# A change to a kernel

A Trainium2 kernel in raw Bass. Each change is traced through the code before it is run; then its result is given, and at the end why.

## The inputs

From the reference program:

~~~python
kernel_name = 'mk_macaron_d1_jaxref_r8_966d9e'
~~~

The reference program's inputs, by name, type and shape:

~~~text
L0_attn_hidden_states: float32 [16, 256, 128]
L0_attn_Wq: float32 [128, 128]
L0_attn_Wk: float32 [128, 128]
L0_attn_Wv: float32 [128, 128]
L0_attn_Wb: float32 [128, 4]
L0_attn_conv_q_w: float32 [128, 4]
L0_attn_conv_k_w: float32 [128, 4]
L0_attn_conv_v_w: float32 [128, 4]
L0_attn_ms_w3: float32 [128, 3]
L0_attn_ms_w15: float32 [128, 15]
L0_attn_ms_w31: float32 [128, 31]
L0_attn_kernel_mix_w: float32 [96, 32]
L0_attn_channel_mixer_w: float32 [128, 128]
L0_attn_fusion_w1: float32 [140, 256]
L0_attn_fusion_b1: float32 [256]
L0_attn_fusion_w2: float32 [256, 12]
L0_attn_fusion_b2: float32 [12]
L0_attn_o_norm_w: float32 [32]
L0_attn_Wo: float32 [128, 128]
L0_ffn_gate_w: float32 [8, 128]
L0_ffn_wi_gate: float32 [8, 512, 128]
L0_ffn_wi_up: float32 [8, 512, 128]
L0_ffn_wo: float32 [8, 128, 512]
~~~

## The kernel

This version passes the check below. Parts that the changes do not touch are left out, as marked.

~~~python
from contextlib import ExitStack
import numpy as np
import concourse.bass as bass
from concourse import mybir
F32 = mybir.dt.float32
F32R = mybir.dt.float32r
BF16 = mybir.dt.bfloat16
U32 = mybir.dt.uint32
ALU = mybir.AluOpType
ACT = mybir.ActivationFunctionType
AX = mybir.AxisListType
P = 128
BATCH, SEQ, D = 16, 256, 128
H, DH = 4, 32
CHUNK = 32
# ... lines 16 to 19 left out
NCH = SEQ // CHUNK
# ... lines 21 to 36 left out
SEQS = GRP * P // SEQ
HALVES = 2
HCH = NCH // HALVES
NH = NCH * H
# ... lines 41 to 43 left out
NGRP = NT // GRP
# ... lines 45 to 87 left out
def bc(ap, shape):
    return ap.to_broadcast(list(shape))
# ... lines 90 to 92 left out
    def sb(self, name, shape, dt=F32):
        return self.ctx.enter_context(self.nc.sbuf_tensor(name, list(shape), dt))
    def ps(self, name, shape, dt=F32):
        return self.ctx.enter_context(self.nc.psum_tensor(name, list(shape), dt))
    def sem(self, name):
        return self.ctx.enter_context(self.nc.semaphore(name))
class Raw:
# ... lines 100 to 110 left out
        self.part = m.sb("part", [P, NEAR + 3, D])
# ... lines 112 to 132 left out
    def folding(self, pool, k, folded):
# ... lines 134 to 198 left out
        pool.tensor_tensor(near[:, 0:3, :], near[:, 0:3, :], self.part[:, NEAR:, DH:D], ALU.add).then_inc(folded, 1)
# ... lines 200 to 214 left out
class Steps:
    def __init__(self, eng, sem, base=0):
        self.eng, self.sem, self.base, self.n = eng, sem, base, 0
    def done(self, ins):
        self.n += 1
        ins.then_inc(self.sem, 1)
        self.eng.wait_ge(self.sem, self.base + self.n)
# ... lines 222 to 238 left out
def mark_spots(dve, link, k, g, base, lane, by_lane, by_base, spots, marked):
# ... lines 240 to 244 left out
    dve.tensor_tensor(spots[:, :, 1, :], by_base,
                      bc(k.spots[:, S_TILE + g * GRP:S_TILE + (g + 1) * GRP].unsqueeze(2), [P, GRP, NL]),
# ... lines 247 to 256 left out
def route(nc, io, keep, raw):
    k = keep
    with ExitStack() as ctx:
        m = Memory(nc, ctx)
        sem = lambda s: m.sem("r1_" + s)
        sb = lambda s, shape, dt=F32: m.sb("r1_" + s, shape, dt)
# ... lines 263 to 323 left out
        def _(dve):
            steps = Steps(dve, chain)
            link = steps.done
# ... lines 327 to 337 left out
            def factor(g):
                dve.wait_ge(rooted, g + 1)
                link(dve.reciprocal(rstd[:, own(g)], std[:, own(g)]))
# ... lines 341 to 351 left out
            def one_hot(g):
                dve.wait_ge(ranked, g + 1)
                link(dve.tensor_tensor(
                    hot[:], bc(k.const[:, C_IOTA:C_IOTA + E].unsqueeze(1).unsqueeze(1), [P, GRP, TOPK, E]),
                    bc(index[:, :, 0:TOPK].unsqueeze(3), [P, GRP, TOPK, E]), ALU.is_equal))
# ... lines 357 to 372 left out
            def mark(g):
# ... lines 374 to 376 left out
                behind(dve, listed, g)
                mark_spots(dve, link, k, g, base[:], lane[:], by_lane[:], by_base[:], spots[:], marked)
            dve.memset(warm[:], 0.0).then_inc(warmed, 1)
            for i, eps in enumerate((LN_EPS, L2_EPS, RMS_EPS)):
# ... lines 381 to 422 left out
            dve.tensor_tensor(k.inv[:], found[:], plist[:, NL:2 * NL], ALU.add).then_inc(indexed, 1)
# ... lines 424 to 427 left out
            link(dve.reciprocal(share[:, :, 0], gap[:]))
# ... lines 429 to 431 left out
        def _(act):
# ... lines 433 to 441 left out
            def keep(g):
                for n in range(2):
                    act.wait_ge(turned, g * 2 + n + 1)
                    act.activation(xT[:, n * 512:n * 512 + 512], ptr[:, n, :], ACT.Copy).then_inc(evac, 1)
# ... lines 446 to 462 left out
        def _(pe):
            def turn(g):
                pe.wait_ge(xgot[g], 16)
                for n in range(2):
                    behind(pe, evac, 2 * g + n - 1 if g else 0)
# ... lines 468 to 471 left out
            def score(g):
# ... lines 473 to 475 left out
                behind(pe, ranked, g - 1)
# ... lines 477 to 479 left out
            def count(g):
                pe.wait_ge(counted, g + 1)
                flat = hot[:].rearrange("p a b c -> p a (b c)")
                pe.matmul(ppos[:, 0:GRP * TOPK * E], k.upper[:], flat, start=True, stop=False)
                for j in range(GRP - 1):
                    pe.matmul(ppos[:, (j + 1) * TOPK * E:GRP * TOPK * E], k.ones[:],
                              bc(flat[:, j:j + 1, :], [P, GRP - 1 - j, TOPK * E]), start=False, stop=False)
                pe.matmul(ppos[:, 0:GRP * TOPK * E], k.ones[:], bc(seen[g % 2][:], [P, GRP, TOPK * E]),
# ... lines 488 to 524 left out
            pe.wait_ge(mgot, 16 * H)
# ... lines 526 to 545 left out
def keep_clock(pe, k, bank, count):
    ident = k.const[:, C_ID:C_ID + P].bitcast(BF16)
    for _ in range(count):
        pe.matmul(bank[:, 0:2 * P], ident[:, 0:P], ident, start=True, stop=True)
def clear_part(sp, table, n, blank, done):
    flat = table.rearrange("(p r) d -> p (r d)", p=P)
    step = blank.shape[1]
    end = min((n + 1) * step, flat.shape[1])
    sp.dma_start(flat[:, n * step:end], blank[:, 0:end - n * step]).then_inc(done, 16)
def clear(sp, table, parts, blank, done):
    flat = table.rearrange("(p r) d -> p (r d)", p=P)
    size = flat.shape[1] // parts
    for n in range(parts):
        sp.dma_start(flat[:, n * size:(n + 1) * size], blank[:, 0:size]).then_inc(done, 16)
def load_expert(sp, io, w, e, got):
    sp.dma_start(w[:].rearrange("p a b -> p (a b)"), io.wexp[bass.ds(e * P, P), :]).then_inc(got, 16)
def experts(nc, io, keep, name, raw=None, spent=None):
    k = keep
    with ExitStack() as ctx:
        m = Memory(nc, ctx)
        sem = lambda s: m.sem(f"{name}_{s}")
        sb = lambda s, shape, dt=F32: m.sb(f"{name}_{s}", shape, dt)
# ... lines 568 to 578 left out
        pt, po = m.ps(f"{name}_pt", [P, 2, 512]), m.ps(f"{name}_po", [P, 2, 512])
# ... lines 580 to 626 left out
        def down_bank(tile):
            return po[:, tile % 2, 0:P]
# ... lines 629 to 696 left out
        def _(pe):
            def turn(q, part):
# ... lines 699 to 702 left out
                behind(pe, xsplit, 2 * q - 1 + part if q else 0)
# ... lines 704 to 712 left out
            def down(tile):
                q, s = divmod(tile, CT)
                par = q % 2
                if s == 0:
                    pe.wait_ge(hidden, NB * q + (NB if q < LAST else FT))
                    behind(pe, dgot[par], 16 * (q // 2))
                if q == LAST and s == 2:
                    pe.wait_ge(hidden, NB * q + NB)
                behind(pe, rready, tile - 1)
# ... lines 722 to 725 left out
            def gate_up(q, n):
                par = q % 2
                c, f = divmod(n, FT)
                behind(pe, hidden, NB * q + n - 1)
                cols = slice(c * HALF, c * HALF + HALF)
                fs = slice(f * P, f * P + P)
                for i, bank in enumerate((pg, pu)):
                    out = bank[n % 2][:, 0:HALF]
# ... lines 734 to 758 left out
        def _(act):
            def high_rows(q, part):
                act.wait_ge(turned, 2 * q + part + 1)
                cols = slice(FIRST_PART, CAP) if part else slice(0, FIRST_PART)
                act.activation(xhi[q % 2][:, cols], pt[:, part, 0:cols.stop - cols.start], ACT.Copy).then_inc(evac, 1)
            def high(q, i):
# ... lines 765 to 767 left out
                act.activation(whi[par][:, i, :], w[par][:, i, :], ACT.Copy).then_inc(rounded, 1)
# ... lines 769 to 843 left out
        def _(pool):
# ... lines 845 to 863 left out
            if raw:
# ... lines 865 to 877 left out
                assert sent == NT
# ... lines 879 to 899 left out
def behind(eng, sem, value):
    if value > 0:
        eng.wait_ge(sem, value)
def substitute(eng, link, nmat, inv, prod, first, last):
    for j in range(first, last):
        shape = [P, CHUNK - 1 - j, j + 1]
        part = prod[:, 0:shape[1] * shape[2]].rearrange("p (i c) -> p i c", i=shape[1])
        factor = nmat[:, j, j + 1:CHUNK].unsqueeze(2)
        link(eng.tensor_tensor(part, bc(inv[:, j:j + 1, 0:j + 1], shape), bc(factor, shape), ALU.mult))
        rest = inv[:, j + 1:CHUNK, 0:j + 1]
        link(eng.tensor_tensor(rest, rest, part, ALU.add))
def attention(nc, io, keep, spent):
    k = keep
    UNITS, TURNS, TERMS = 6, 8, 3
    QUARTERS, QN = 4, NCH // 4
# ... lines 915 to 917 left out
    Z_APART, Z_STACKED, Z_NEAR = 0, 1, 2
    strip = lambda i: slice(i * CHUNK, i * CHUNK + CHUNK)
    with ExitStack() as ctx:
        m = Memory(nc, ctx)
        sem = lambda s: m.sem("a_" + s)
        sb = lambda s, shape, dt=F32: m.sb("a_" + s, shape, dt)
        second = k.w[:].rearrange("p a b -> p (a b)")[:, 0:GRP * D].rearrange("p (j d) -> p j d", d=D)
        stat, mv = sb("stat", [P, GRP, 6]), sb("mv", [P, GRP, 2])
        std, rstd = sb("std", [P, GRP]), sb("rstd", [P, GRP])
        xhi, xlo = ([sb(f"x{n}{i}", [P, SEQS, XW], F32R) for i in range(2)] for n in ("hi", "lo"))
        kq = sb("kq", [P, 3, NCH, SEQS, CHUNK])
# ... lines 929 to 944 stand in the diff
        at_first = lambda begin, shape: k.first_rows[:, begin:begin + int(np.prod(shape))]
        z = [at_first(0, (NCH, SEQS, CHUNK)).rearrange("p (n s c) -> p n s c", n=NCH, s=SEQS)] \
            + [sb(f"z{i}", [P, NCH, SEQS, CHUNK])[:] for i in (1, 2)]
# ... lines 948 to 955 left out
        lg = [sb(f"lg{i}", [P, HCH * H, 3]) for i in range(2)]
        top, oss, ors = sb("ltop", [P, HCH * H]), sb("oss", [P, HCH * H]), sb("ors", [P, HCH * H])
# ... lines 958 to 971 left out
        pp = m.ps("a_pp", [P, 3, 512])
        po = m.ps("a_po", [P, 2, 512])
        pc = m.ps("a_pc", [P, 512])
        pread, pstate = pc[:, 0:P], pc[:, P:2 * P]
        oback = (pp[:, 1, :], pp[:, 2, :])
        mixback = (pp[:, 1, :], pc[:])
        chain, subchain = sem("chain"), sem("subchain")
# ... lines 979 to 982 left out
        projected, bprojected, silued, tanhed, squared, sumsq, measured = (
            sem(n) for n in ("projected", "bprojected", "silued", "tanhed", "squared", "sumsq", "measured"))
        ksquared, ksummed, krooted = (sem(n) for n in ("ksquared", "ksummed", "krooted"))
# ... lines 986 to 993 stand in the diff
        meaned, meanturned, meankept, meanlow, hidden, gelued = (
            sem(n) for n in ("meaned", "meanturned", "meankept", "meanlow", "hidden", "gelued"))
        gated, lowered, powered, mixed, sqd, summed, orooted = (
            sem(n) for n in ("gated", "lowered", "powered", "mixed", "sqd", "summed", "orooted"))
        scaled, oturned, okept, done, added = (sem(n) for n in ("scaled", "oturned", "okept", "done", "added"))
# ... lines 999 to 1001 left out
            sem(n) for n in ("gapped", "rpowered", "counted", "placed", "posread", "slotted"))
        shared, rfactored = sem("shared"), sem("rfactored")
        ranked, aside = sem("ranked"), sem("aside")
# ... lines 1005 to 1010 stand in the diff
            rows = io.token.rearrange("(n p) d -> p n d", p=P)
            sp.dma_start(second, rows[:, 0:GRP, :]).then_inc(loaded[0], 16)
            sp.wait_ge(loaded[0], 16)
# ... lines 1014 to 1019 left out
            sp.dma_start(io.out[NTOK:, :].rearrange("(n p) d -> p n d", p=P), bc(k.const[:, 0:D].unsqueeze(1), [P, 2 * CT, D])).then_inc(k.written, 16)
# ... lines 1021 to 1024 left out
            for a in range(NGRP):
# ... lines 1026 to 1031 left out
                for half in range(HALVES):
                    behind(sp, zdone, 6 * a + 3 * half - 1)
                    for done, part, stack in ((vhigh, vhi, shi), (vlow, vlo, slo)):
                        sp.wait_ge(done, 2 * a + 2)
                        for r in range(ROWS):
                            at = LAGS - 1 - NEAR - r + half * P
                            sp.dma_start(stack[r * DH:r * DH + DH, :, :].bitcast(F32),
                                         part[0:DH, :, at:at + P].bitcast(F32)).then_inc(shifted, 16)
# ... lines 1040 to 1044 left out
        def _(pool):
            def fetch(a, first=0, last=GRP):
                behind(pool, combined, a)
                for j in range(first, last):
                    gather(pool, io.rows, k.slot[:, a * GRP + j, 0:1], second[:, j, :], k.fetched)
            def in_read(g, n):
                pool.wait_ge(outs, NCH * g + n + 1)
            def in_step(g, n):
                pool.wait_ge(updated if n < NCH - 1 else outs, (7 * g + n + 1) if n < NCH - 1 else 8 * g + NCH)
            def put(r, first, last):
# ... lines 1055 to 1057 left out
                for n in range(first, last):
                    tile = r * GRP + n % GRP
                    if n < GRP:
                        scatter(pool, k, io, tile, k.queued[1])
# ... lines 1062 to 1071 stand in the diff
                for j in range(CHUNK - 1):
# ... lines 1073 to 1079 stand in the diff
                fetch(a, 0, 2)
                in_read(g, 0)
                fetch(a, 2, 4)
                in_step(g, 0)
# ... lines 1084 to 1128 left out
        def _(pe):
            ident = k.const[:, C_ID:C_ID + P]
            def turn(a):
                pe.wait_ge(normed, a + 1)
                for b in range(2):
                    behind(pe, zkept, 6 * (a - 1) + 3 - b if a else 0)
# ... lines 1135 to 1177 left out
            def scales(q, at, count):
                a, half = divmod(q, 2)
                for i in range(at, min(at + count, SCALES)):
# ... lines 1181 to 1183 left out
                    bank = 0 if kind == Z_NEAR else 1
# ... lines 1185 to 1189 left out
                    elif first and half and a + 1 < NGRP:
                        pe.wait_ge(silued, UNITS * (a + 1) + 3 + bank)
                    elif first and half:
                        pe.wait_ge(zkept, 6 * a + 3 - bank)
                    elif first:
                        pe.wait_ge(silued, UNITS * a + 6 - bank)
# ... lines 1196 to 1202 left out
                    mm = pe.matmul(pz[:, bank, :].rearrange("p (s l) -> p s l", s=SEQS), w[:, kind + lag, :],
# ... lines 1204 to 1207 left out
            def lengths(a, b):
                pe.wait_ge(squared, 2 * a + b + 1)
                if not b:
                    behind(pe, mskept, 2 * a - 1)
                for n in range(NCH):
                    mm = pe.matmul(pp[64 * b:64 * b + 64, 1, n * H:n * H + H],
                                   sq[:, n, :, :].rearrange("p s c -> p (s c)"),
                                   k.const[:, C_HEAD:C_HEAD + H], start=True, stop=True)
# ... lines 1216 to 1218 left out
            def turn_values(g, half):
                if half:
                    pe.wait_ge(vkept, 2 * g + 1)
                else:
                    behind(pe, posread, g)
                for i in range(HCH):
                    mm = pe.transpose(pp[:, 0, i * P:i * P + P], chunks(v32[:], half * HCH + i), ident)
                mm.then_inc(vturned, 1)
            def gram(a, j):
# ... lines 1228 to 1233 stand in the diff
                    n = j * QN + i
                    for s in range(SEQS):
                        at = (i * SEQS + s) * 64
                        for h in range(H):
                            mm = pe.matmul(pp[strip(h), 2, at:at + 64].rearrange("p (t c) -> p t c", t=2),
# ... lines 1239 to 1274 stand in the diff
                pe.wait_ge(stated, 7 * g + n)
                if n == 1:
# ... lines 1277 to 1282 stand in the diff
                                       start=True, stop=True)
                mm.then_inc(reads, 1)
                for s in range(SEQS):
                    at = (n % HCH * SEQS + s) * DH
                    for h in range(H):
                        pe.matmul(po[strip(h), n // HCH, at:at + DH], kq[strip(h), g % 2 * 2, n, s, :],
                                  state[strip(h), strip(s)], start=(n == HCH and s == 0), stop=False,
                                  skip_group_check=True)
            def update(g, n):
                if n:
                    pe.wait_ge(subbed, 7 * g + n)
                else:
                    pe.wait_ge(ukept, 2 * g + 1)
                    behind(pe, okept, 2 * g)
                    behind(pe, crossed, 2 * g - 1)
                if n < NCH - 1:
                    for s in range(SEQS):
                        for h in range(H):
                            mm = pe.matmul(pstate[strip(h), strip(s)], kn[g % 2][strip(h), n, s, :],
                                           u[strip(h), n, s, :], start=True, stop=True)
                    mm.then_inc(updated, 1)
                for s in range(SEQS):
                    at = (n % HCH * SEQS + s) * DH
                    for h in range(H):
                        mm = pe.matmul(po[strip(h), n // HCH, at:at + DH], loc[g % 2][strip(h), n * SEQS + s, :],
                                       u[strip(h), n, s, :], start=(n == 0 and s == 0), stop=True,
                                       skip_group_check=True)
                mm.then_inc(outs, 1)
            def turn_outputs(q):
                g, half = divmod(q, 2)
                pe.wait_ge(crossed, q + 1)
                if half and g + 1 < NGRP:
                    pe.wait_ge(masked, QUARTERS * (g + 1) + QUARTERS)
                elif half:
                    pe.wait_ge(ukept, 2 * g + 2)
# ... lines 1318 to 1324 left out
            def channels(q):
# ... lines 1326 to 1329 left out
                else:
                    behind(pe, okept, q - 1)
                    pe.wait_ge(measured, a + 1)
                for i in range(HCH):
                    for n, part in enumerate(z):
                        mm = pe.matmul(pp[:, 1, i * P:i * P + P], chunks(part, half * HCH + i), k.chan[:, n, :],
                                       start=(n == 0), stop=(n == 2))
                mm.then_inc(chaned, 1)
            def turn_means(q):
# ... lines 1339 to 1343 left out
                for i in range(HCH):
                    mm = pe.transpose(pp[0:STACK, 1, i * P:i * P + P], mean[:, i, :], ident)
                mm.then_inc(meanturned, 1)
            def hide(q, f):
# ... lines 1348 to 1355 left out
                bank = pp[:, f, :]
                at = PAD + half * P
                cols = slice(f * P, f * P + P)
                for i, (x, w) in enumerate(((xhi, k.w1_hi), (xlo, k.w1_hi), (xhi, k.w1_lo))):
                    pe.matmul(bank.rearrange("p (s l) -> p s l", s=SEQS), w[:, cols], x[g % 2][:, :, at:at + P],
                              start=(i == 0), stop=False)
                pe.matmul(bank.rearrange("p (s n c) -> p s n c", s=SEQS, n=HCH), k.w1s[:, cols], meanT[:].rearrange("p n s c -> p s n c"), start=False,
                          stop=True).then_inc(hidden, 1)
            def logits(q):
                pe.wait_ge(gelued, 2 * q + 2)
                for i in range(HCH):
                    for f in range(2):
                        mm = pe.matmul(pp[:, 0, i * NOUT:i * NOUT + NOUT], chunks(hdn[:, f, :, :, :], i), k.w2[:, f, :],
# ... lines 1369 to 1378 left out
            def output(q):
# ... lines 1380 to 1384 left out
                for s in range(SEQS):
                    mm = pe.matmul(pp[:, 0, s * P:s * P + P], oT[:, s, :, :].rearrange("p n c -> p (n c)"), k.wout[:],
                                   start=True, stop=True)
                mm.then_inc(done, 1)
            def route_turn(r, half):
# ... lines 1390 to 1396 left out
                bank = pz[:, 0, :] if r == NGRP - 1 and not half else pp[:, 0, :]
                for i in range(4):
                    mm = pe.transpose(bank[:, i * P:i * P + P], k.x[:, r * GRP + 2 * i + half, :], ident)
                mm.then_inc(rturned, 1)
            def route_score(r, first=0, last=GRP):
# ... lines 1402 to 1404 left out
                bank = po[:, 0, :] if r == NGRP - 1 else pp[:, 0, :]
                for t in range(first, last):
                    j = t % 4 * 2 + t // 4
                    mm = pe.matmul(bank[:, j * E:j * E + E], x2T[:, t * P:t * P + P], k.gate[:], start=True, stop=True)
                if last == GRP:
                    mm.then_inc(scored, 1)
            def route_count(r):
                pe.wait_ge(counted, r + 1)
                pe.wait_ge(read_scores, r + 1)
                flat = hot[:].rearrange("p a b c -> p a (b c)")
                ppos = pp[:, 0, :]
                pe.matmul(ppos[:, 0:GRP * TOPK * E], k.upper[:], flat, start=True, stop=False)
                for j in range(GRP - 1):
                    pe.matmul(ppos[:, (j + 1) * TOPK * E:GRP * TOPK * E], k.ones[:],
                              bc(flat[:, j:j + 1, :], [P, GRP - 1 - j, TOPK * E]), start=False, stop=False)
                pe.matmul(ppos[:, 0:GRP * TOPK * E], k.ones[:], bc(seen[r % 2][:], [P, GRP, TOPK * E]),
# ... lines 1421 to 1424 left out
            def stage(g):
# ... lines 1426 to 1434 left out
                    if ahead:
                        at["values"] = values(a, at["values"], share(VALUES_AT if here else VALUES_FIRST))
                def slot(f):
# ... lines 1438 to 1453 stand in the diff
                        route_count(r)
                    if ahead and f in (6, 7, 8, 9):
                        gram(a, f - 6)
# ... lines 1457 to 1467 left out
                for n in range(NCH):
# ... lines 1469 to 1474 left out
                assert not ahead or (at["keys"], at["values"]) == (KEYS, VALUES)
                assert not here or at["scales"] == SCALES
# ... lines 1477 to 1538 left out
        def _(dve):
            steps = Steps(dve, chain)
            link = steps.done
            tile = lambda a, j: k.x[:, a * GRP + j, :]
            by_head = lambda ap: ap.rearrange("p n (h d) -> p (n h) d", h=H)
# ... lines 1544 to 1565 left out
            def normalise(a, mv, std, rstd, rooted, normed, first=0, end=GRP):
                dve.wait_ge(rooted, a + 1)
                if not first:
                    link(dve.reciprocal(rstd[:], std[:]))
# ... lines 1570 to 1579 left out
            def low_values(a, unit):
                b = 1 - unit
                dve.wait_ge(vhigh, 2 * a + unit + 1)
                part = lambda ap: ap[:, 2 * b:2 * b + 2, LAGS - 1:LAGS - 1 + SEQ].rearrange("p s (n c) -> p s n c", n=NCH)
                dve.tensor_tensor(part(vlo), v32[:, :, 2 * b:2 * b + 2, :].rearrange("p n s c -> p s n c"),
                                  part(vhi), ALU.subtract).then_inc(vlow, 1)
            flat = lambda ap: ap.rearrange("p n s c -> p (n s c)")
            both = lambda ap: ap.rearrange("p a b -> p (a b)")
            def cross_keys(a):
                dve.wait_ge(silued, UNITS * a + 2)
                dve.transpose(flat(kn[a % 2][:]), flat(kq[:, 1, :, :, :])).then_inc(kkept, 1)
            def cross_values(a):
# ... lines 1592 to 1613 stand in the diff
                own = slice(j * QN * SEQS, (j + 1) * QN * SEQS)
                dve.tensor_tensor(low[:].rearrange("p e m -> p m e")[:, own, :], part(1 - a % 2),
                                  bc(bvk[:, 2, own].unsqueeze(2), lanes), ALU.mult)
# ... lines 1617 to 1628 stand in the diff
                dve.wait_ge(measured, a + 1)
# ... lines 1630 to 1643 stand in the diff
                dve.wait_ge(reads, 7 * g + n)
                now = u[:, n, :, :].rearrange("p s d -> p (s d)")
                dve.tensor_tensor(now, now, pread, ALU.subtract).then_inc(subbed, 1)
# ... lines 1647 to 1652 left out
            def cross_outputs(q):
                dve.wait_ge(outs, 4 * q + 4)
                dve.transpose(flat(oraw), po[:, q % 2, :]).then_inc(crossed, 1)
            def scale_out(q):
                g, half = divmod(q, 2)
                dve.wait_ge(returned, q + 1)
                dve.tensor_tensor(delta[half][:].rearrange("p n (h d) -> p n h d", h=H),
                                  oback[half].rearrange("p (n h d) -> p n h d", n=HCH, h=H),
                                  bc(rn[g % 2][:, half * HCH:half * HCH + HCH, :].unsqueeze(3), [P, HCH, H, DH]),
                                  ALU.mult).then_inc(oscaled, 1)
            def means(q):
# ... lines 1664 to 1667 left out
                behind(dve, meanturned, q)
                own = slice(half * HCH, half * HCH + HCH)
                for i, src in enumerate((ms[q % 3][:], delta[half][:], v[:, own, :])):
                    last = dve.tensor_reduce(mean[:, :, i * H:i * H + H],
                                             src.rearrange("p n (h d) -> p n h d", h=H), AX.X, ALU.add,
# ... lines 1673 to 1677 left out
            def low_means(q):
# ... lines 1679 to 1681 left out
                dve.scalar_tensor_tensor(part, pp[rows, 1, :], 1.0 / DH, part, ALU.mult,
                                         ALU.subtract).then_inc(meanlow, 1)
            def lower(q):
                dve.wait_ge(gated, q + 1)
                part = lg[q % 2]
                link(dve.tensor_tensor(part[:].rearrange("p (n h) b -> p n (h b)", n=HCH),
                                       pp[:, 0, 0:HCH * NOUT].rearrange("p (n b) -> p n b", n=HCH),
                                       bc(k.b2[:].unsqueeze(1), [P, HCH, NOUT]), ALU.add))
                link(dve.tensor_reduce(top[:], part[:], AX.X, ALU.max))
                dve.tensor_tensor(part[:], part[:], bc(top[:].unsqueeze(2), [P, HCH * H, 3]),
                                  ALU.subtract).then_inc(lowered, 1)
            def mixture(q):
                half = q % 2
                part = lg[q % 2]
                weight = lambda i: bc(part[:, :, i:i + 1], [P, HCH * H, DH])
# ... lines 1697 to 1699 left out
                link(dve.reciprocal(top[:], top[:]))
                link(dve.tensor_tensor(part[:], part[:], bc(top[:].unsqueeze(2), [P, HCH * H, 3]), ALU.mult))
# ... lines 1702 to 1709 left out
            def rescale(q):
                half = q % 2
                dve.wait_ge(orooted, q + 1)
                link(dve.reciprocal(ors[:], ors[:]))
                dve.tensor_tensor(by_head(delta[half][:]), by_head(delta[half][:]),
                                  bc(ors[:].unsqueeze(2), [P, HCH * H, DH]), ALU.mult).then_inc(scaled, 1)
            def add_output(q):
                g, half = divmod(q, 2)
                dve.wait_ge(done, q + 1)
                x = k.x[:, g * GRP:(g + 1) * GRP, :].rearrange("p (s f) d -> p s f d", f=HALVES)[:, :, half, :]
                dve.tensor_tensor(x, x, pp[:, 0, :].rearrange("p (s d) -> p s d", s=SEQS), ALU.add).then_inc(added, 1)
            def pick(r):
                dve.wait_ge(scored, r + 1)
                scores = po[:, 0, 0:GRP * E] if r == NGRP - 1 else pp[:, 0, 0:GRP * E]
# ... lines 1724 to 1733 left out
            def one_hot(r):
                dve.wait_ge(ranked, r + 1)
                link(dve.tensor_tensor(
                    hot[:], bc(k.const[:, C_IOTA:C_IOTA + E].unsqueeze(1).unsqueeze(1), [P, GRP, TOPK, E]),
                    bc(index[:, :, 0:TOPK].unsqueeze(3), [P, GRP, TOPK, E]), ALU.is_equal))
# ... lines 1739 to 1743 left out
            def shares(r):
# ... lines 1745 to 1747 left out
                link(dve.reciprocal(share[:, :, 0], gap[:]))
                link(dve.tensor_tensor(share[:, :, 1], share[:, :, 0], ratio[:], ALU.mult))
                dve.tensor_scalar(k.xn[:, own, D + 1:ROW], share[:], 0.5, None, ALU.mult).then_inc(shared, 1)
            def assign(r):
                own = slice(r * GRP, (r + 1) * GRP)
                dve.wait_ge(placed, r + 1)
                dve.tensor_tensor(hits[:], pp[:, 0, 0:GRP * TOPK * E].rearrange("p (a b) -> p a b", b=E),
# ... lines 1755 to 1761 left out
            def even(g, n):
# ... lines 1763 to 1771 left out
                if ahead and n == 3:
                    weights(a)
                    mask(a, 0)
                    if not here:
                        dve.wait_ge(rooted, g + 3)
                        link(dve.reciprocal(rstd[:], std[:]))
# ... lines 1778 to 1831 left out
            def stage(g):
# ... lines 1833 to 1836 left out
                for n in range(NCH):
# ... lines 1838 to 1842 left out
                    if here and n < NCH - 1:
# ... lines 1844 to 1872 left out
                    for j in range(0, GRP, 2):
                        dve.bn_stats(stat[:, j, :], tile(g, j))
                if ahead:
# ... lines 1876 to 1883 stand in the diff
                    add_output(2 * g + 1)
            for i in range(2):
                dve.memset(xhi[i][:, :, 0:PAD].bitcast(F32), 0.0)
# ... lines 1887 to 1907 left out
            link(dve.reciprocal(rrstd[:], rstd1[:]))
# ... lines 1909 to 1914 left out
        def _(act):
# ... lines 1916 to 1924 left out
            def high_rows(a, b):
                act.wait_ge(turned, 2 * a + b + 1)
                act.activation(xhi[a % 2][:, 2 * b:2 * b + 2, PAD:PAD + SEQ],
                               pz[:, b, :].rearrange("p (s l) -> p s l", s=2), ACT.Copy).then_inc(xhigh, 1)
            by_seq = lambda ap, b: ap[:, :, 2 * b:2 * b + 2, :].rearrange("p n s c -> p s n c")
            bank = lambda b: pz[:, b, :].rearrange("p (s n c) -> p s n c", s=2, n=NCH)
            def silu_keys(a, b):
                act.wait_ge(projected, UNITS * a + b + 1)
                if not b:
                    behind(act, kkept, a)
                act.activation(by_seq(kq[:, 1, :, :, :], b), bank(b), ACT.Silu).then_inc(silued, 1)
            def tanh_betas(a, b):
                act.wait_ge(bprojected, 2 * a + b + 1)
                raw = low[:].rearrange("p a b -> p (a b)").rearrange("p (n s c) -> p n s c", n=NCH, s=SEQS)
                act.activation(by_seq(raw, b), bank(b), ACT.Tanh, scale=0.5).then_inc(tanhed, 1)
            def square_keys(a):
                act.wait_ge(kkept, a + 1)
                act.activation(inv[:].rearrange("p a b -> p (a b)"), kn[a % 2][:].rearrange("p n s d -> p (n s d)"),
                               ACT.Square).then_inc(ksquared, 1)
            def root_keys(a):
                act.wait_ge(ksummed, a + 1)
                act.activation(ksum[:], ksum[:], ACT.Sqrt, bias=k.eps[:, 1:2]).then_inc(krooted, 1)
            def silu_queries(a, b):
                act.wait_ge(projected, UNITS * a + b + 3)
                part = kq[:, a % 2 * 2, :, :, :]
                act.activation(by_seq(part, b), bank(b), ACT.Silu).then_inc(silued, 1)
                act.wait_ge(silued, UNITS * a + b + 3)
                behind(act, sumsq, 2 * a + b)
                act.activation(sq[:], part[:, :, 2 * b:2 * b + 2, :], ACT.Square).then_inc(squared, 1)
            def silu_values(a, unit):
                b = 1 - unit
                act.wait_ge(projected, UNITS * a + unit + 5)
                if not unit:
                    behind(act, vready, a)
                act.activation(by_seq(v32, b), bank(b), ACT.Silu).then_inc(silued, 1)
                act.wait_ge(silued, UNITS * a + unit + 5)
                act.activation(vhi[:, 2 * b:2 * b + 2, LAGS - 1:LAGS - 1 + SEQ].rearrange("p s (n c) -> p s n c", n=NCH),
                               by_seq(v32, b), ACT.Copy).then_inc(vhigh, 1)
            def keep_values(g, half):
                act.wait_ge(vturned, 2 * g + half + 1)
                if not half:
                    behind(act, mixed, 2 * g)
                act.activation(v[:, half * HCH:half * HCH + HCH, :].rearrange("p n d -> p (n d)"), pp[:, 0, :],
                               ACT.Copy).then_inc(vkept, 1)
            def measure(a):
                act.wait_ge(sumsq, 2 * a + 2)
# ... lines 1971 to 1979 stand in the diff
                last = act.activation(z[kind][head, at:at + HCH, :, delay:], raw[:, :, :, 0:CHUNK - delay], ACT.Copy)
                if delay:
                    over = HCH - q % 2
                    last = act.activation(z[kind][head, at + 1:at + over + 1, :, 0:delay],
                                          raw[:, 0:over, :, CHUNK - delay:], ACT.Copy)
                return last
            def keep_apart(q):
                act.wait_ge(zdone, 3 * q + 1)
                behind(act, chaned, q)
                for h, delay in enumerate((0, 1, 2, NEAR)):
                    last = keep_part(q, Z_APART, h, h + 1, delay)
                last.then_inc(zkept, 1)
            def keep_stacked(q):
                act.wait_ge(zdone, 3 * q + 2)
                behind(act, chaned, q)
# ... lines 1995 to 1997 left out
            def keep_near(q):
                act.wait_ge(zdone, 3 * q + 3)
                behind(act, chaned, q)
                keep_part(q, Z_NEAR, ROWS - 1, ROWS, SPILL)
                keep_part(q, Z_NEAR, 0, ROWS - 1, 0).then_inc(zkept, 1)
            def keep_scales(q):
                act.wait_ge(chaned, q + 1)
                behind(act, mixed, q - 2)
                act.activation(ms[q % 3][:].rearrange("p n d -> p (n d)"), pp[:, 1, :], ACT.Copy).then_inc(mskept, 1)
            def keep_means(q):
                act.wait_ge(meanturned, q + 1)
                behind(act, hidden, 2 * q)
                act.activation(meanT[:].rearrange("p n s c -> p (n s c)"), pp[0:STACK, 1, :], ACT.Copy,
                               scale=1.0 / DH).then_inc(meankept, 1)
            def gelu(q, f):
                act.wait_ge(hidden, 2 * q + f + 1)
                behind(act, gated, q)
                behind(act, scored, q // 2)
                act.activation(hdn[:, f, :, :, :], pp[:, f, :].rearrange("p (s n c) -> p n s c", s=SEQS, n=HCH), ACT.Gelu,
# ... lines 2017 to 2023 left out
            def root_mix(q):
                act.wait_ge(summed, q + 1)
                act.activation(ors[:], oss[:], ACT.Sqrt, bias=k.eps[:, 2:3], scale=1.0 / DH).then_inc(orooted, 1)
            def keep_mixture(q):
                act.wait_ge(oturned, q + 1)
                behind(act, done, q)
                act.activation(oT[:].rearrange("p s n c -> p n s c"),
                               mixback[q % 2].rearrange("p (n s c) -> p n s c", n=HCH, s=SEQS),
                               ACT.Copy).then_inc(okept, 1)
# ... lines 2033 to 2035 left out
            def route_keep(r, half):
                act.wait_ge(rturned, 2 * r + half + 1)
                bank = pz[:, 0, :] if r == NGRP - 1 and not half else pp[:, 0, :]
                act.activation(x2T[:, half * 512:half * 512 + 512], bank, ACT.Copy).then_inc(revac, 1)
# ... lines 2040 to 2136 left out
class Kept:
    def __init__(self, m):
# ... lines 2139 to 2165 left out
        self.spots, self.inv = m.sb("spots", [P, S_END]), m.sb("inverse", [P, NL], U32)
# ... lines 2167 to 2197 left out
def channel_rows(w):
    rows = lambda h: w[h * DH:h * DH + DH]
# ... lines 2200 to 2203 left out
def shifted_lags(w31):
    lag = NEAR + np.arange(ROWS)[:, None] + ROWS * np.arange(ROWS)[None, :]
    return np.concatenate([w31[0:DH][:, LAGS - 1 - lag[r]] for r in range(ROWS)], axis=0)
def layouts(inputs):
    a = {n: np.asarray(v) for n, v in inputs.items()}
    at = lambda n: a["L0_attn_" + n]
    ff = lambda n: a["L0_ffn_" + n]
    wo = ff("wo").transpose(0, 2, 1).reshape(E, FT, P, D).transpose(0, 2, 1, 3).reshape(E, P, F)
    out = {
# ... lines 2213 to 2221 left out
        "mixs": np.tile(at("kernel_mix_w")[2 * DH:3 * DH], (ROWS, 1)), "ms31s": shifted_lags(at("ms_w31")),
# ... lines 2223 to 2236 left out
~~~

## The check

Each version is built for the chip and then run in the instruction-level simulator with its race detector on. The run must end, and the outputs must be finite and agree with the reference within bounds. A version can fail by a data race, a semaphore race, a deadlock, NaN or inf, wrong values, a read of memory that it has not written, or a refusal by the build. The simulator fills memory that was never written with NaN and refuses most reads of bytes that still belong to an earlier tile. The race detector takes semaphore waits and drains, with what follows from them, as order. Queue order serves between TensorE's matmuls and transposes, except in the row-tile case below; on another engine it does not order a compute instruction's write after an earlier compute instruction's read, whatever the distance. It also counts as data races, when nothing orders them, two engines on one PSUM bank and 32-partition quadrant, reads included; two matmuls from different row tiles of one tiling mode into one bank and quadrant; and two Pool instructions in which different Q7 cores both read or both write the same 16 partitions, the cores being counted from each operand's start partition. A wait on an engine's compute instruction covers its earlier compute instructions. Most reads of SBUF or PSUM bytes last written under another tensor's name are refused, padding included.

## Change 1, to the kernel above

~~~diff
--- before.py
+++ after.py
@@ -929,16 +929,15 @@
         v32 = sb("v32", [P, NCH, SEQS, CHUNK])
         vhi, vlo = (sb(f"v{n}", [P, SEQS, VW], F32R) for n in ("hi", "lo"))
         sq = sb("sq", [P, NCH, 2, CHUNK])
-        kn = [sb(f"kn{i}", [P, NCH, SEQS, DH]) for i in range(2)]
-        vh = sb("vh", [P, NCH, SEQS, DH])
+        kv = sb("kv", [P, 3, NCH, SEQS, DH])
+        kn, vh = [kv[:, 0], kv[:, 2]], kv[:, 1]
         v = sb("v", [P, NCH, D])
         root = sb("root", [P, NCH, H])
         rn = [sb(f"rn{i}", [P, NCH, H]) for i in range(2)]
         ksum, beta, bvk = sb("ksum", [P, NH]), sb("beta", [P, NH]), sb("bvk", [P, 3, NH])
         low, nmat, inv = sb("low", [P, CHUNK, NH]), sb("nmat", [P, CHUNK, CHUNK]), sb("inv", [P, CHUNK, CHUNK])
         prod = k.first_rows[:, NCH * SEQS * CHUNK:NCH * SEQS * CHUNK + CHUNK * CHUNK // 4]
-        solve_u = low[:].rearrange("p a b -> p (a b)").rearrange("p (g i) -> p g i", i=CHUNK)
-        solve_w = nmat
+        solve_by = low[:].rearrange("p a b -> p (a b)").rearrange("p (g i) -> p g i", i=CHUNK)
         loc = [sb(f"loc{i}", [P, NH, CHUNK]) for i in range(2)]
         u, wT = sb("u", [P, NCH, SEQS, DH]), sb("wT", [P, NCH, SEQS, CHUNK])
         state = sb("state", [P, SEQS * DH])
@@ -986,8 +985,8 @@
         factored, inverted = sem("factored"), sem("inverted")
         vlow, vhigh = sem("vlow"), sem("vhigh")
         kkept, vready, vturned, vkept = sem("kkept"), sem("vready"), sem("vturned"), sem("vkept")
-        grammed, masked, prepared, weighted = sem("grammed"), sem("masked"), sem("prepared"), sem("weighted")
-        usolved, ukept, wsolved, wkept = sem("usolved"), sem("ukept"), sem("wsolved"), sem("wkept")
+        grammed, masked, prepared = sem("grammed"), sem("masked"), sem("prepared")
+        solved, ukept, wkept = sem("solved"), sem("ukept"), sem("wkept")
         reads, subbed, updated, stated, outs = (sem(n) for n in ("reads", "subbed", "updated", "stated", "outs"))
         crossed, returned, oscaled = sem("crossed"), sem("returned"), sem("oscaled")
         zdone, zkept, chaned, mskept = sem("zdone"), sem("zkept"), sem("chaned"), sem("mskept")
@@ -1005,6 +1004,12 @@
         OWN = GRP // 2
         shifted, leveled = sem("shifted"), sem("leveled")
         block = ctx.enter_context(nc.Block(no_gpsimd_drain=True))
+        INVERT_STEPS = 1 + 2 * (CHUNK - 1)
+        U_AT = lambda g: 1 - g % 2
+        halves_of = lambda g, t: [bank.rearrange("p (m t c) -> p m t c", t=2, c=CHUNK)[:, :, t, :]
+                                  for bank in (pp[:, 2, :], po[:, 1, :])]
+        def blanks(a):
+            return 2 + (a - 1) * INVERT_STEPS if a else 1
         @block.sync
         def _(sp):
             sp.sem_clear(spent)
@@ -1062,10 +1067,9 @@
                     else:
                         line_up(pool, k, io, tile)
             def invert(a):
-                steps = Steps(pool, subchain, 2 + (a - 1) * 64 if a else 0)
+                steps = Steps(pool, subchain, blanks(a) - 1)
                 pool.wait_ge(ksummed, a + 1)
                 steps.done(pool.memset(inv[:], 0.0))
-                steps.done(pool.memset(inv[:].rearrange("p a b -> p (a b)")[:, 0:CHUNK * CHUNK:CHUNK + 1], 1.0))
                 if not a:
                     return
                 pool.wait_ge(factored, a + 1)
@@ -1073,7 +1077,7 @@
                     substitute(pool, steps.done, nmat, inv, prod, j, j + 1)
                     if a >= 2 and j in PUT_AT:
                         put(a - 2, PUT_AT.index(j), PUT_AT.index(j) + 1)
-                assert steps.n == 64
+                assert steps.n == INVERT_STEPS
                 pool.sem_inc(inverted, 1)
             def fetch_all(a):
                 g = a - 2
@@ -1228,6 +1232,7 @@
                 if j == 0:
                     pe.wait_ge(silued, UNITS * a + 4)
                     behind(pe, ukept, 2 * a)
+                    behind(pe, wkept, 2 * a)
                 else:
                     pe.wait_ge(masked, QUARTERS * a + j)
                 for i in range(QN):
@@ -1239,36 +1244,26 @@
                                            kq[strip(h), 1, n, s, :], kq[strip(h), a % 2:a % 2 + 2, n, s, :],
                                            start=True, stop=True)
                 mm.then_inc(grammed, 1)
-            def solve_values(g, half):
+            def solve(g, half):
                 if half:
                     pe.wait_ge(ukept, 2 * g + 1)
+                    pe.wait_ge(wkept, 2 * g + 1)
                 else:
                     pe.wait_ge(prepared, g + 1)
                     pe.wait_ge(vready, g + 1)
                     pe.wait_ge(masked, QUARTERS * g + QUARTERS)
                     behind(pe, oscaled, 2 * g)
-                for i in range(HCH):
-                    n = half * HCH + i
-                    for s in range(SEQS):
-                        at = (i * SEQS + s) * DH
-                        for h in range(H):
-                            mm = pe.matmul(pp[strip(h), 2, at:at + DH], solve_u[strip(h), n * SEQS + s, :],
-                                           vh[strip(h), n, s, :], start=True, stop=True)
-                mm.then_inc(usolved, 1)
-            def solve_keys(g, half):
-                if half:
-                    pe.wait_ge(wkept, 2 * g + 1)
-                else:
-                    pe.wait_ge(weighted, g + 1)
                     behind(pe, crossed, 2 * g)
                 for i in range(HCH):
                     n = half * HCH + i
+                    bank = po[:, 1, :] if i >= HCH // 2 else pp[:, 2, :]
                     for s in range(SEQS):
-                        at = (i * SEQS + s) * CHUNK
+                        at = (i % (HCH // 2) * SEQS + s) * 2 * DH
                         for h in range(H):
-                            mm = pe.matmul(po[strip(h), 1, at:at + CHUNK], kn[g % 2][strip(h), n, s, :],
-                                           solve_w[strip(h), n * SEQS + s, :], start=True, stop=True)
-                mm.then_inc(wsolved, 1)
+                            mm = pe.matmul(bank[strip(h), at:at + 2 * DH].rearrange("p (t c) -> p t c", t=2),
+                                           solve_by[strip(h), n * SEQS + s, :],
+                                           kv[strip(h), g % 2:g % 2 + 2, n, s, :], start=True, stop=True)
+                mm.then_inc(solved, 1)
             def read(g, n):
                 if n == 0:
                     return
@@ -1277,6 +1272,7 @@
                     pe.wait_ge(wkept, 2 * g + 1)
                 if n == HCH:
                     pe.wait_ge(wkept, 2 * g + 2)
+                    pe.wait_ge(ukept, 2 * g + 2)
                 for s in range(SEQS):
                     for h in range(H):
                         mm = pe.matmul(pread[strip(h), strip(s)], wT[strip(h), n, s, :], state[strip(h), strip(s)],
@@ -1438,16 +1434,12 @@
                     if here and not f:
                         if not g:
                             at["keys"] = keys(a, 0, KEYS_BEFORE)
-                        solve_values(g, 0)
+                        solve(g, 0)
                     large(f, 0)
-                    if here and not f:
-                        solve_keys(g, 0)
                     if behind_it and f in (1, 2):
                         route_turn(r, f - 1)
-                    if here and f == 1:
-                        solve_values(g, 1)
-                    if here and f == 3:
-                        solve_keys(g, 1)
+                    if here and f == 2:
+                        solve(g, 1)
                     if behind_it and f == 4:
                         route_score(r)
                     if behind_it and f == 8:
@@ -1592,22 +1584,21 @@
                 dve.wait_ge(silued, UNITS * a + 6)
                 link(dve.transpose(flat(vh[:]), flat(v32[:])))
                 heads = vh[:].rearrange("p n s d -> p (n s) d")
-                dve.tensor_tensor(heads, heads, bc(bvk[:, 0, :].unsqueeze(2), [P, NH, DH]), ALU.mult).then_inc(vready, 1)
+                dve.tensor_tensor(heads, heads, bc(ksum[:].unsqueeze(2), [P, NH, DH]), ALU.mult).then_inc(vready, 1)
             def sum_keys(a):
                 dve.wait_ge(ksquared, a + 1)
                 dve.tensor_reduce(ksum[:], both(inv[:]).rearrange("p (m d) -> p m d", d=DH), AX.X,
                                   ALU.add).then_inc(ksummed, 1)
             def betas(a):
                 dve.wait_ge(tanhed, 2 * a + 2)
-                behind(dve, wsolved, 2 * a)
                 link(dve.transpose(both(nmat[:]), both(low[:])))
                 dve.tensor_scalar(beta[:], both(nmat[:])[:, 0:NH * CHUNK:CHUNK], 0.5, 0.5, ALU.mult, ALU.add)
             def weights(a):
                 dve.wait_ge(krooted, a + 1)
-                link(dve.reciprocal(ksum[:], ksum[:]))
-                link(dve.tensor_tensor(bvk[:, 0, :], beta[:], ksum[:], ALU.mult))
-                dve.scalar_tensor_tensor(bvk[:, 2, :], bvk[:, 0, :], -1.0, ksum[:], ALU.mult, ALU.mult)
-                link(dve.tensor_tensor(bvk[:, 1, :], bvk[:, 0, :], ksum[:], ALU.mult))
+                link(dve.reciprocal(bvk[:, 0, :], ksum[:]))
+                link(dve.tensor_tensor(bvk[:, 1, :], beta[:], bvk[:, 0, :], ALU.mult))
+                dve.scalar_tensor_tensor(bvk[:, 2, :], bvk[:, 1, :], -1.0, bvk[:, 0, :], ALU.mult, ALU.mult)
+                link(dve.tensor_tensor(bvk[:, 1, :], bvk[:, 1, :], bvk[:, 0, :], ALU.mult))
             def mask(a, j):
                 dve.wait_ge(grammed, QUARTERS * a + j + 1)
                 part = lambda t: pp[:, 2, :].rearrange("p (m t c) -> p m t c", t=2, c=CHUNK)[:, :, t, :]
@@ -1617,12 +1608,13 @@
                 dve.tensor_tensor(loc[a % 2][:, own, :], part(a % 2),
                                   bc(k.const[:, C_INC:C_INC + CHUNK].unsqueeze(1), lanes), ALU.mult).then_inc(masked, 1)
             def invert_first(first, last):
-                dve.wait_ge(subchain, 2)
                 dve.wait_ge(factored, 1)
                 substitute(dve, link, nmat, inv, prod, first, last)
                 if last == CHUNK - 1:
                     dve.sem_inc(inverted, 1)
             def factors(a):
+                dve.wait_ge(subchain, blanks(a))
+                dve.transpose(both(inv[:])[:, 0:CHUNK * CHUNK:CHUNK + 1], bvk[:, 1, :])
                 dve.wait_ge(masked, QUARTERS * a + QUARTERS)
                 dve.transpose(both(nmat[:]), both(low[:])).then_inc(factored, 1)
             def query_lengths(a):
@@ -1630,14 +1622,13 @@
                 dve.reciprocal(rn[a % 2][:], root[:])
             def prepare(a):
                 dve.wait_ge(inverted, a + 1)
-                dve.transpose(solve_u.rearrange("p g i -> p i g"), inv[:]).then_inc(prepared, 1)
-            def prepare_keys(a):
-                dve.wait_ge(prepared, a + 1)
-                dve.tensor_tensor(solve_w[:], solve_u, bc(bvk[:, 1, :].unsqueeze(2), [P, NH, CHUNK]),
-                                  ALU.mult).then_inc(weighted, 1)
+                dve.transpose(solve_by.rearrange("p g i -> p i g"), inv[:]).then_inc(prepared, 1)
             def keep_w(g, half):
-                dve.wait_ge(wsolved, 2 * g + half + 1)
-                dve.tensor_copy(flat(wT[:, half * HCH:half * HCH + HCH, :, :]), po[:, 1, :]).then_inc(wkept, 1)
+                dve.wait_ge(solved, 2 * g + half + 1)
+                for i, part in enumerate(halves_of(g, 1 - U_AT(g))):
+                    n = half * HCH + i * (HCH // 2)
+                    last = dve.transpose(flat(wT[:, n:n + HCH // 2, :, :]), part)
+                last.then_inc(wkept, 1)
             def subtract(g, n):
                 if n in (1, HCH):
                     dve.wait_ge(ukept, 2 * g + 1 + n // HCH)
@@ -1876,8 +1867,6 @@
                     prepare(a)
                 if later:
                     low_rows(g + 2, 0)
-                if ahead:
-                    prepare_keys(a)
                 if later:
                     low_rows(g + 2, 1)
                 if here:
@@ -1971,9 +1960,11 @@
                 act.activation(root[:].rearrange("p n h -> p (n h)"), pp[:, 1, 0:NH], ACT.Sqrt,
                                bias=k.eps[:, 1:2]).then_inc(measured, 1)
             def keep_u(g, half):
-                act.wait_ge(usolved, 2 * g + half + 1)
-                act.activation(u[:, half * HCH:half * HCH + HCH, :, :].rearrange("p n s d -> p (n s d)"), pp[:, 2, :],
-                               ACT.Copy).then_inc(ukept, 1)
+                act.wait_ge(solved, 2 * g + half + 1)
+                for i, part in enumerate(halves_of(g, U_AT(g))):
+                    n = half * HCH + i * (HCH // 2)
+                    last = act.activation(u[:, n:n + HCH // 2, :, :].rearrange("p n s d -> p (n s) d"), part, ACT.Copy)
+                last.then_inc(ukept, 1)
             def keep_part(q, kind, first, end, delay):
                 head, at = slice(first * DH, end * DH), q % 2 * HCH
                 raw = pz[head, 0 if kind == Z_NEAR else 1, :].rearrange("p (s n c) -> p n s c", s=SEQS, n=HCH)
~~~

### Trace

1. Hunks in order.
 - Buffers: `kn` and `vh` become slices of one `kv` [P,3,NCH,SEQS,DH]. `solve_u` becomes `solve_by` (bytes of `low`), and `solve_w` (`nmat`) goes.
 - Semaphores: `weighted`, `usolved` and `wsolved` go, `solved` comes.
 - Helpers: `INVERT_STEPS`, `U_AT`, `halves_of` over banks `pp[:,2]` and `po[:,1]`, and `blanks`.
 - Pool `invert`: one memset, without the diagonal of ones.
 - PE: `gram` adds a `wkept` wait. `solve` replaces the two solves, over both banks. `read` adds a `ukept` wait at HCH.
 - PE `slot`: half 0 at f=0, half 1 at f=2.
 - DVE: `cross_values` multiplies by `ksum`. `betas` drops its `wsolved` wait. `weights` keeps `ksum` and reuses `bvk` rows. `factors` writes the diagonal of `inv`. `prepare_keys` goes. `keep_w` transposes out of both banks.
 - ACT: `keep_u` copies out of both banks.

2. Algebra. Does a diagonal seed give the same result? `substitute` adds inv[j]·N[i,j] to each later row, so a seed D = beta/|k|² gives T·D. Then w = T·D·K, which is what `solve_w` formed by multiplying by `bvk[:,1]`. For u, the old input was v·beta/|k|. The new one is T·D·(v·|k|), the same value, and `ksum` now stays |k| because the reciprocal goes to `bvk[:, 0, :]`. The values agree.

3. Slices. For even g, `kv[..., 0:2]` is kn0 then vh, and U_AT is 1. For odd g, `1:3` is vh then kn1, and U_AT is 0. `keep_w` takes the other t. `wT` needs [d, c], and the 32x32 transpose of [c, d] gives that. The indices hold.

4. Solve shapes. With SEQS=4 and HCH=4, `at` = (i%2·4+s)·64. First is 0, a middle one (i=1, s=0) is 256, last is 448, ending at 512 fp32, one full bank. i=0,1 go to `pp[:,2]` and i=2,3 to `po[:,1]`. `halves_of` yields [128,8,32] per bank, matching n:n+2 over 4 sequences. K=32 rows and 32 output partitions stay on the strip. The transpose in `keep_w` has a 2-D output and a 3-D input, 256 elements each. Whether the builder objects is not printed, so it carries no verdict.

5. `subchain` counts. blanks(0)=1: base 0, memset to 1. blanks(1)=2: base 1, memset to 2, end 1+63=64. blanks(2)=65: base 64, memset to 65. INVERT_STEPS = 1+62 = 63 matches the assert. `factors` waits `blanks(a)`, writes the diagonal, then increments `factored` on a later DVE transpose. Pool waits on `factored`, which covers the diagonal write. For a=0 `invert_first` also waits `factored`. These counts close.

6. `weights`. Is every reuse of a `bvk` row ordered? The new lines are:
 `dve.scalar_tensor_tensor(bvk[:, 2, :], bvk[:, 1, :], -1.0, bvk[:, 0, :], ...)`, with no link, and directly after it
 `link(dve.tensor_tensor(bvk[:, 1, :], bvk[:, 1, :], bvk[:, 0, :], ALU.mult))`.
 The first reads row 1 and the second writes row 1. `link` calls `then_inc` and waits after its own instruction, so nothing waits between the two. The preceding link covers only the product that formed row 1. The check says DVE queue order does not order a write after an earlier read. The old code read row 0 and `ksum` here and wrote row 1, so it had no such overlap. This is a data race on every pass through `weights`, the first one included.

7. Evacuation of the solve banks. Who reads them, and under which waits? ACT `keep_u` has `act.wait_ge(solved, 2 * g + half + 1)` and then reads `pp[:, 2, :]` followed by `po[:, 1, :]`. DVE `keep_w` has `dve.wait_ge(solved, 2 * g + half + 1)` and then reads the same two banks in the same order. For g=0, half 0, both pass at solved=1. Each covers 128 partitions, so all four quadrants are shared, and only the t columns differ. Could `ukept` order them? `keep_w` does not wait on it, and `keep_u` does not wait on `wkept`. `subtract(g, 1)` does wait `ukept`, but it is a separate routine and `keep_w` shows no such wait inside. The Trainium skill's PSUM page states that ScalarE-read with VectorE-read in one bank and quadrant raises a collision even on disjoint columns. Formerly ACT read only `pp[:,2]` and DVE only `po[:,1]`, so this meeting is new. The surrounding issue order is partly left out, but no printed line separates the pair.

8. Bank reuse on PE. Half 1 waits both `ukept` and `wkept` at 2g+1, and half 0 waits `oscaled` and `crossed` at 2g. `gram` j=0 waits both keeps at 2a. `update` at n=0 waits `ukept` 2g+1 only. Its writes with n<HCH go to `po[:,0]`, and `read` at HCH, before any `po[:,1]` output write, waits `wkept` and `ukept` 2g+2. That reuse closes.

9. Removed waits. `betas` lost `wsolved`. PE no longer reads `nmat`, and the last readers are the substitution steps, which `prepare` joins through `inverted`. The order of the write of `low` by `tanh_betas` against the later solve at f=2 rests on lines left out. No increment or wait of the removed semaphores remains in the printed lines. No cyclic wait appears: `factors` needs only Pool's memset, which needs `ksummed`, and that comes earlier on DVE.

10. Weighing. The algebra, slices and counts hold, so wrong values or a hang look unlikely. Ranked first is the in-place write of `bvk[:, 1, :]` after the unlinked read, which is adjacent in print and unordered on every schedule. Next is the ACT/DVE shared read of `pp[:,2]` and `po[:,1]`. Both are data races, so the forecast is that the race detector will report one.

Verdict before the run: it fails with a data race (chance of passing: 4 in 100).

### Result

The version failed with a data race.

~~~text
PsumBankConflict: PSUM bank conflict (core 0): Activation READ(a_pp) and the earlier DVE READ(a_pp) both use PSUM bank 4, partitions 0-31, and nothing orders them: the earlier instruction is DVE instruction #685 and engine Activation is only synchronized with DVE instructions through #684.
Prior Instruction I-9994 : DVE StreamTranspose wait:S[a_solved]>=1 out=[dt.float32@a_wT_set:[[1024, 128], [1, 256]]] in=[dt.float32@a_pp_set+1024:[[1536, 128], [64, 8], [1, 32]]] 
Current Instruction I-11116 : ACT Activation wait:S[a_solved]>=1 out=[dt.float32@a_u_set:[[1024, 128], [1, 256]]] in=[dt.float32@a_pp_set+1056:[[1536, 128], [64, 8], [1, 32]], 0, 1, 0] func=ActivationFunctionType.Copy 
~~~

## Trying a fix

Step 7 found this fault. DVE #685 is `keep_w` reading `a_pp+1024` and the Activation is `keep_u` reading `a_pp+1056`, both after `a_solved>=1`; bank 4 is `pp[:, 2, :]`. `keep_w` must wait for `ukept`. The unlinked `bvk` read from step 6 is mended too.

~~~diff
--- before.py
+++ after.py
@@ -1598,5 +1598,5 @@
                 link(dve.reciprocal(bvk[:, 0, :], ksum[:]))
                 link(dve.tensor_tensor(bvk[:, 1, :], beta[:], bvk[:, 0, :], ALU.mult))
-                dve.scalar_tensor_tensor(bvk[:, 2, :], bvk[:, 1, :], -1.0, bvk[:, 0, :], ALU.mult, ALU.mult)
+                link(dve.scalar_tensor_tensor(bvk[:, 2, :], bvk[:, 1, :], -1.0, bvk[:, 0, :], ALU.mult, ALU.mult))
                 link(dve.tensor_tensor(bvk[:, 1, :], bvk[:, 1, :], bvk[:, 0, :], ALU.mult))
             def mask(a, j):
@@ -1626,4 +1626,5 @@
             def keep_w(g, half):
                 dve.wait_ge(solved, 2 * g + half + 1)
+                dve.wait_ge(ukept, 2 * g + half + 1)
                 for i, part in enumerate(halves_of(g, 1 - U_AT(g))):
                     n = half * HCH + i * (HCH // 2)
~~~

`ukept` counts one per half, so 2g+half+1 puts both ACT reads before both DVE reads. The message ties ACT only to DVE #684, so the first new wait closes no cycle; later halves rest on left-out order. `link` counts its own step. A deadlock there, or a race over `low` or `kv` so far hidden, remains possible, but passing is somewhat more likely. Chance of passing: 64 in 100.

The patched version deadlocked.

~~~text
DeadlockException: Deadlock detected!
simulate(): machine quiescent with 25 timeline(s) still parked — deadlock:
  core 0 I-10004: parked on SemWait { wait: SyncWait { sync_type: semaphore, id: 221, ant_name: Some("a_updated"), wait_mode: sem_ge_imm, wait_value: Some(2), wait_reg: None }, receive_overhead_ns: 7 }
  core 0 I-10006: parked on DeviceAcquire { device: Engine { engine: DVE, component: WAIT_STAGE }, role: OTHER, parts: DeviceParts { mask: 65535, mode: 0 } }
  core 0 I-10008: parked on DeviceAcquire { device: Engine { engine: DVE, component: WAIT_STAGE }, role: OTHER, parts: DeviceParts { mask: 65535, mode: 0 } }
  core 0 I-10009: parked on DeviceAcquire { device: Engine { engine: DVE, component: WAIT_STAGE }, role: OTHER, parts: DeviceParts { mask: 65535, mode: 0 } }
[cut]
~~~

### A second try, on top of the first

The run reports no bank conflict before it stops, and a deadlock now shows. The wait parked is `a_updated>=2`, and the entries behind it want the DVE wait stage, so DVE likely waits there, not at the added `ukept` wait. The rest is cut. `updated` reaches 2 in `update(0, 1)` on PE, and `update(0, 0)` needed `ukept` 1, so PE stopped between them. Change 1 moved the half that ACT keeps second from `f == 1` to `f == 2`, behind `large(2, 0)`. ACT likely still reaches `keep_u(0, 1)`, which wants `solved` 2, before the evacuation that `large(2, 0)` awaits: PE waits for ACT and ACT for PE. The half has to be issued at `f == 1` again. That keeps the joint solve; ACT's schedule is not printed.

~~~diff
--- before.py
+++ after.py
@@ -1439,5 +1439,5 @@
                     if behind_it and f in (1, 2):
                         route_turn(r, f - 1)
-                    if here and f == 2:
+                    if here and f == 1:
                         solve(g, 1)
                     if behind_it and f == 4:
~~~

At `f == 1` `solved` 2 no longer stands behind `large(2, 0)`, which would break the likely cycle. `solve(g, 1)` still waits for both keeps of half 0, and both depend only on work before it in the printed lines. The wait for `wkept` now comes earlier on PE than before, and a hidden race over `low`, `kv` or a bank may show. The left-out schedules leave this a little better than even. Chance of passing: 60 in 100.

The patched version passed the check.

The passing run bears out both repairs: the `ukept` wait and `f == 1` cure the faults, though the patched version was not run on a chip. No run tested the added `link` alone. "so PE stopped between them" is inferred: the message shows only `a_updated` below 2. The cycle rested on left-out ACT lines. The run that deadlocked also had the added `ukept` wait and `link`, so no run shows whether change 1 alone would deadlock. Given up are the overlap of the two keeps and the later half-1 solve.

## Why change 1 failed

The rule that decides the race stands in the check: two engines on one PSUM bank and quadrant conflict, reads included, unless something orders them. Before the change, `keep_u` on ACT read only `pp[:, 2, :]` and `keep_w` on DVE only `po[:, 1, :]`.

The second fault falls under another rule: an in-order engine must not place the increment that a peer waits for behind work that needs the peer's later instructions. The last two runs bear out that, with the new waits in place, issuing half 1 at `f == 2` came too late. The exact ACT wait is in left-out lines.

A chip would be harmed by the race too. The Trainium skill's PSUM page reports `PSUM_COLLISION` and mostly wrong data for overlapping ScalarE and VectorE reads, disjoint columns included.

The trace in hindsight. Step 7 decided the race.

Step 6 is not borne out in "This is a data race on every pass through `weights`": the first `weights` must precede the solve, yet the first report names the PSUM pair. The patched version links the two instructions.

Step 10 is false in "Ranked first is the in-place write": the reported fault is the shared PSUM read. Its "a hang look unlikely" and "No cyclic wait appears" in step 9 are not borne out either. The second run, which also had the added waits, deadlocked, and moving half 1 back to `f == 1` cured it.

Step 8 is false in "`update` at n=0 waits `ukept` 2g+1 only": it also has `behind(pe, okept, 2 * g)` and `behind(pe, crossed, 2 * g - 1)`.

Step 9 is false in "`factors` needs only Pool's memset": it also waits for `masked` to reach `QUARTERS * a + QUARTERS`. Step 4's doubt about the transpose operands is settled, since the build ran.

To carry over. When a fused matmul packs two results into one PSUM bank, check that the engines evacuating them are ordered against each other. Disjoint columns and a shared wait on the producer do not separate ScalarE and VectorE reads. When the fused work is also issued later than one of its parts was, check each consumer's program order for a cycle.
